# A change to a kernel

A Trainium2 kernel in raw Bass. Each change is traced through the code before it is run; then its result is given, and at the end why.

## The inputs

The reference program's inputs, by name, type and shape:

~~~text
x: float32 [32, 128, 128]
ctx_1024: float32 [32, 128, 128]
mask_BxS2_if1: int32 [32, 128]
mask_BxS2_ik1: int32 [32, 128]
L0_xattn_W0: float32 [128, 128]
L0_xattn_W1: float32 [128, 128]
L0_ffn_router_w: float32 [8, 128]
L0_ffn_w1: float32 [8, 512, 128]
L0_ffn_b1: float32 [8, 512]
L0_ffn_w2: float32 [8, 128, 512]
L0_ffn_b2: float32 [8, 128]
L1_xattn_Wq: float32 [128, 128]
L1_xattn_bq: float32 [128]
L1_xattn_Wk: float32 [128, 128]
L1_xattn_bk: float32 [128]
L1_xattn_Wv: float32 [128, 128]
L1_xattn_bv: float32 [128]
L1_xattn_Wp: float32 [128, 128]
L1_xattn_bp: float32 [128]
L1_ffn_router_w: float32 [8, 128]
L1_ffn_router_b: float32 [8]
L1_ffn_W: float32 [8, 128, 256]
L1_ffn_V: float32 [8, 128, 256]
L1_ffn_W_out: float32 [8, 256, 128]
L2_xattn_ln1_w: float32 [128]
L2_xattn_ln1_b: float32 [128]
L2_xattn_ln2_w: float32 [128]
L2_xattn_ln2_b: float32 [128]
L2_xattn_Wq: float32 [128, 1024]
L2_xattn_Wkv: float32 [128, 2048]
L2_xattn_Wo: float32 [1024, 128]
L2_ffn_gate_w: float32 [128, 8]
L2_ffn_gate_up_w: float32 [8, 128, 512]
L2_ffn_down_w: float32 [8, 256, 128]
L3_xattn_Wq_w: float32 [128, 128]
L3_xattn_Wq_b: float32 [128]
L3_xattn_Wk_w: float32 [128, 128]
L3_xattn_Wk_b: float32 [128]
L3_ffn_gate_w: float32 [128, 8]
L3_ffn_w1: float32 [8, 128, 512]
L3_ffn_b1: float32 [8, 512]
L3_ffn_w2: float32 [8, 512, 128]
L3_ffn_b2: float32 [8, 128]
~~~

## The kernel

This version passes the check below. Parts that the changes do not touch are left out, as marked.

~~~python
from contextlib import ExitStack
import concourse.bass as bass
from concourse import mybir
import numpy as np
ALU = mybir.AluOpType
ACT = mybir.ActivationFunctionType
AX = mybir.AxisListType
F32 = mybir.dt.float32
BF16 = mybir.dt.bfloat16
I32 = mybir.dt.int32
U32 = mybir.dt.uint32
F32R = mybir.dt.float32r
P = 128
B = 32
G = 4
NG = B // G
E = 8
H1 = 512
# ... lines 19 to 21 left out
FAR = 1.0e6
CAPACITY = 256
RSQRT_SEED = 1597463007.0
# ... lines 25 to 32 stand in the diff
    BIAS_AT[_n] = (_at, _w)
    _at += _w
BIAS_WIDTH = _at
ROUTER_B_AT = BIAS_WIDTH
BIAS_TOTAL = BIAS_WIDTH + P
# ... lines 38 to 40 left out
        self.counter, self.seen = counter, 0
# ... lines 42 to 49 left out
        self.counter.value = self.base + turns * len(self.names)
class Chain:
    def __init__(self, eng):
        self.eng = eng
    def link(self, ins=None):
        self.eng.drain()
class Counter:
    def __init__(self, sem):
        self.sem, self.value = sem, 0
# ... lines 59 to 65 left out
        self.PE, self.ACT, self.DVE, self.POOL = (Steps(c, n) for c, n in zip(counters, (pe, act, dve, pool)))
# ... lines 67 to 69 left out
def build(nc, A, out):
    with ExitStack() as top:
        names = set()
        def sb_in(ctx, name, shape, dt=F32):
            while name in names:
                name += "_"
            names.add(name)
            return ctx.enter_context(nc.sbuf_tensor(name, shape, dt))
        def sb(name, shape, dt=F32):
            return sb_in(top, name, shape, dt)
        def counter(name):
            return Counter(top.enter_context(nc.semaphore(name)))
        ps = top.enter_context(nc.psum_tensor("psum_banks", [P, 8, 512], F32))
        bank = [ps[:, i, :] for i in range(8)]
        X = sb("x_rows", [P, B, P])
        XN = sb("normed_rows", [P, B, P])
# ... lines 86 to 95 stand in the diff
        iota8 = sb("iota8", [P, E])
# ... lines 97 to 103 stand in the diff
        LG = sb("logits", [P, B, E])
        POS = sb("slots", [P, 2, B], U32)
        SOURCE = sb("source_rows", [P, TILES_TOP2], U32)
        WT = sb("mix_weights", [P, 2, B])
        tile_expert = sb("tile_expert", [1, TILES_TOP2], I32)
        iota_tile = sb("iota_tile", [P, TILES_TOP2])
        iota_slot = sb("iota_slot", [P, P])
# ... lines 111 to 113 left out
        ys = nc.dram_tensor("expert_rows", [TILES_TOP2 * P, P], F32).ap()
        bias_dram = nc.dram_tensor("bias_split", [3, BIAS_TOTAL], BF16).ap()
# ... lines 116 to 130 left out
        pe_done = counter("pe_done")
        act_done = counter("act_done")
# ... lines 133 to 135 left out
        rows_loaded = counter("rows_loaded")
# ... lines 137 to 141 left out
        rows_here = counter("rows_here")
        sorted_in = [counter(f"sorted_in{i}") for i in range(4)]
# ... lines 144 to 155 stand in the diff
        weights_a = counter("weights_a")
        weights_b = counter("weights_b")
# ... lines 158 to 162 left out
        def group(t, g):
            return t[:, bass.ds(g * G, G), :]
# ... lines 165 to 170 stand in the diff
        def group_rows(name, i, w):
            at = (i * W + w) * G
            return A[name][at:at + G].rearrange("t p d -> p t d")
        with ExitStack() as ph:
# ... lines 175 to 182 left out
            def _(pool):
                for c in stream_counters:
                    pool.drain().then_inc(c[3].sem, 1)
                pool.memset(ident[:, :], 0.0).then_inc(pool_done.sem, 1)
# ... lines 187 to 205 left out
            def _(dve):
                for c in stream_counters:
                    dve.drain().then_inc(c[2].sem, 1)
# ... lines 209 to 211 left out
            def _(pe):
                for c in stream_counters:
                    pe.drain().then_inc(c[0].sem, 1)
            @block.scalar
            def _(act):
                for c in stream_counters:
                    act.drain().then_inc(c[1].sem, 1)
                for w in range(W):
                    act.dma_start(group(CT, w), group_rows("ctx_1024", 0, w)).then_inc(ctx_loaded[w].sem, 16)
                act.dma_start(wsmall[:, 0, :], A["L0_xattn_W0"]).then_inc(first_weights.sem, 16)
                act.dma_start(wsmall[:, 1, :], A["L0_xattn_W1"]).then_inc(first_weights.sem, 16)
        dve_done.value, pool_done.value = 1, 4
# ... lines 224 to 226 left out
        def load_the_rest(sp, bsp, mbf, mraw):
            def load(dst, src, by_element=False, c=loaded):
                sp.dma_start(dst, src, allow_slow_non_contiguous=by_element).then_inc(c.sem, 16)
                c.value += 16
# ... lines 231 to 235 left out
            for name, width in BIAS_PARTS:
                at = BIAS_AT[name][0] // P
                src = A[name] if len(A[name].shape) == 1 else A[name].rearrange("e f -> (e f)")
                load(braw[:, at:at + width // P], src.rearrange("(p c) -> p c", p=P), c=split_raw)
# ... lines 240 to 246 stand in the diff
                load(wraw[:, i, :], A[name])
            load(router[:, 1, :], A["L1_ffn_router_w"].rearrange("e h -> h e"), True)
            load(router[:, 2, :], A["L2_ffn_gate_w"])
            load(router[:, 3, :], A["L3_ffn_gate_w"])
            for i, name in enumerate(("L3_xattn_Wq_b", "L3_xattn_Wk_b", "L2_xattn_ln1_w", "L2_xattn_ln1_b",
                                      "L2_xattn_ln2_w", "L2_xattn_ln2_b")):
                load(cols[:, i:i + 1], A[name].rearrange("(p a) -> p a", a=1))
            sp.wait_ge(bias_split_made.sem, 3)
            for k in range(3):
                for name, width in BIAS_PARTS + [("router_b", P)]:
                    at = BIAS_AT.get(name, (ROUTER_B_AT,))[0]
                    sp.dma_start(bias_dram[k, at:at + width].rearrange("(p c) -> p c", p=P),
                                 bsp[:, k, at // P:(at + width) // P]).then_inc(bias_stored.sem, 16)
            sp.wait_ge(masks_split_made.sem, 1)
# ... lines 261 to 272 stand in the diff
            bits = work[:, 2, :].bitcast(I32)
            ch.link(dve.tensor_scalar(sq, var, EPS, None, ALU.add))
            dve.tensor_scalar(half, sq, -0.5, None, ALU.mult)
            ch.link(dve.tensor_scalar(bits, sq.bitcast(I32), 1, None, ALU.logical_shift_right))
            ch.link(dve.tensor_scalar(rstd.bitcast(I32), bits, -1.0, RSQRT_SEED, ALU.mult, ALU.add))
            for _ in range(3):
                ch.link(dve.tensor_tensor(sq, rstd, rstd, ALU.mult))
                ch.link(dve.tensor_tensor(sq, sq, half, ALU.mult))
                ch.link(dve.scalar_tensor_tensor(rstd, sq, 1.5, rstd, ALU.add, ALU.mult))
        def norm_all(dve, ch, st, src, dst, signal, free=None, here=None):
# ... lines 283 to 309 left out
        def combine(dve, ch, g, slots):
            for k in range(slots):
                for j in range(G):
                    t = g * G + j
                    xt = flat(X[:, bass.ds(t, 1), :])
# ... lines 315 to 360 left out
        def tail_act(act, g, i, S, tl, turn_bank):
            act.wait_ge(S.pe.sem, S.PE.at(i, "turn_tail"))
            act.copy(flat(tl["turned"][:, :, :]), turn_bank[:, :]).then_inc(S.act.sem, S.ACT.tick("tail_turned"))
# ... lines 364 to 380 left out
        def attention_0():
            with ExitStack() as ph:
# ... lines 383 to 476 left out
                def _(act):
                    def body(w, i, S, t):
                        g, A_, B_ = i * W + w, t["A"], t["B"]
                        act.wait_ge(S.pe.sem, S.PE.at(i, "turn_ctx"))
                        act.copy(flat(group(CTT, g)), A_[:, :]).then_inc(S.act.sem, S.ACT.tick("ctx_turned"))
# ... lines 482 to 484 left out
                        act.copy(t["keys"][:, 1, :], A_[:, :]).then_inc(S.act.sem, S.ACT.tick("keys_kept"))
                        yield
                        for h in range(2):
                            act.wait_ge(S.pe.sem, S.PE.at(i, f"turn_u{h}"))
                            act.copy(flat(t["uT"][:, :, :]), B_[:, :]).then_inc(S.act.sem, S.ACT.tick(f"u_turned{h}"))
# ... lines 490 to 496 left out
                            act.copy(flat(t["probsT"]), B_[:, :]).then_inc(S.act.sem, S.ACT.tick(f"p_turned{h}"))
# ... lines 498 to 502 left out
                def _(dve):
                    ch = Chain(dve)
                    def body(w, i, S, t):
                        g, A_ = i * W + w, t["A"]
                        for h in range(2):
# ... lines 508 to 516 left out
                            for j in range(G):
                                dst, add = (t["u"][:, j, :], t["u"][:, j, :]) if h == 0 else (x_tile(g)(j), t["xu"][:, j, :])
# ... lines 519 to 529 left out
                        tail_norms(dve, ch, i, SS, st, T)
                        weave(tail_dve(dve, ch, i * W + w, i, SS[w], T[w]["tl"], T[w]["A"]) for w in range(W))
# ... lines 532 to 537 stand in the diff
                oh = sb_in(ph, "one_hot", [P, 2, B, E])
                ohb = sb_in(ph, "one_hot_bf", [P, B, E], BF16)
# ... lines 540 to 572 left out
                def _(pool):
                    def eight(i, s, first):
                        pool.wait_ge(tiles_marked.sem, i + (marked0 + 1))
                        pool.tensor_tensor(hot_tile[:, s, :, :], hot_tile[:, s, :, :].bitcast(F32),
                                           pair_row[:, :, :].rearrange("p b k -> p (b k)")[:, bass.ds(i * EIGHT, EIGHT)].unsqueeze(2).to_broadcast([P, EIGHT, n_tiles]),
                                           ALU.mult).then_inc(pairs_made.sem, 1)
                    eights(pool, eight)
                dv, pv, av = dve_done.value, pe_done.value, act_done.value
                @block.vector
                def _(dve):
# ... lines 583 to 595 left out
                    if top == 2:
                        dve.tensor_tensor(ohb[:, :, :], oh[:, 0, :, :], oh[:, 1, :, :], ALU.add).then_inc(dve_done.sem, 1)
                        dve.tensor_tensor(expo[:, :, 0], MX[:, :, 1], MX[:, :, 0], ALU.subtract).then_inc(dve_done.sem, 1)
                    else:
                        dve.tensor_copy(ohb[:, :, :], oh[:, 0, :, :]).then_inc(dve_done.sem, 1)
                        dve.tensor_tensor(expo[:, :, :], LG[:, :, :], MX[:, :, 0:1].to_broadcast([P, B, E]), ALU.subtract).then_inc(dve_done.sem, 1)
                    dve.wait_ge(pe_done.sem, pv + 1)
# ... lines 603 to 637 left out
                    ch.link(dve.scalar_tensor_tensor(slot_row[:, :], slot_tile[:, :], -float(P), slots, ALU.mult, ALU.add))
                    eights(dve, eight)
                    if not capacity:
                        ch.link(dve.tensor_tensor(tcmp[:, 0:n_tiles, :], iota_tile[0:1, 0:n_tiles].unsqueeze(2).to_broadcast([1, n_tiles, E]),
# ... lines 642 to 648 stand in the diff
                    if top == 2:
                        ch.link(dve.tensor_scalar(tmp[:, :, 0], expo[:, :, 1], 1.0, None, ALU.add))
                        ch.link(dve.reciprocal(WT[:, 0, :], tmp[:, :, 0]))
                        ch.link(dve.tensor_tensor(WT[:, 1, :], WT[:, 0, :], expo[:, :, 1], ALU.mult))
                        if capacity:
                            dve.tensor_tensor(WT[:, :, :], WT[:, :, :], keep[:, :, :], ALU.mult)
                    else:
                        ch.link(dve.tensor_reduce(tmp[:, :, 0], expo[:, :, :], AX.X, ALU.add))
                        dve.reciprocal(WT[:, 0, :], tmp[:, :, 0])
                @block.scalar
                def _(act):
                    act.wait_ge(dve_done.sem, dv + 2)
                    if top == 2:
                        act.activation(expo[:, :, 1], expo[:, :, 0], ACT.Exp).then_inc(act_done.sem, 1)
# ... lines 663 to 673 stand in the diff
                    pe.matmul(bank[0][:, 0:B * E], tri[:, :], ohb[:, :, :].rearrange("p b e -> p (b e)"), start=True, stop=True)
# ... lines 675 to 689 stand in the diff
                            ins = pe.matmul(bank[7][:, 0:n_tiles], hot_row[:, s, r, :], hot_tile[:, s, r, :], start=first and s == 0 and r == 0, stop=True, skip_group_check=True)
                        ins.then_inc(pairs_summed.sem, 1)
# ... lines 692 to 699 stand in the diff
        def experts(layer):
# ... lines 701 to 721 stand in the diff
                        for u in range(UNROLL):
                            step(q * UNROLL + (2 + u), (2 + u) % UNROLL)
                    for k in range(n_tiles - 2, n_tiles + 1):
                        step(k, k % UNROLL)
                def exists(j):
# ... lines 727 to 739 stand in the diff
                        if j >= 4:
                            pool.wait_ge(rows_turned.sem, j + (rows_turned.value - 3))
# ... lines 742 to 752 stand in the diff
                                pe.wait_ge(sorted_in[u].sem, sorted_in[u].value + 16 * (j // 4 + 1))
# ... lines 754 to 862 stand in the diff
        def gather_group(pool, g, top):
            for t in range(g * G, (g + 1) * G):
                for k in range(top):
                    dst = (XN, Y1)[k]
                    pool.indirect_dma_start(dst[:, t, :], None, ys, bass.IndirectOffsetOnAxis(ap=POS[:, k, t:t + 1], axis=0)).then_inc(gathered[g % 2].sem, 16)
# ... lines 868 to 872 left out
                c.value += 16 * G * top * NG // 2
            rows_here.value += NG
# ... lines 875 to 881 stand in the diff
                        (W2[:, 0:E * 256].rearrange("p (c d) -> p c d", d=P), A["L1_ffn_W_out"].rearrange("e (c p) d -> p (e c) d", p=P))]
            elif layer == 2:
# ... lines 884 to 890 stand in the diff
            done.value += 16 * len(srcs)
        def combine_and_store(top):
            with nc.Block() as block:
# ... lines 894 to 904 left out
                def _(sp):
                    with sp.Fori(0, NG) as g:
                        sp.wait_ge(combined.sem, g + 1)
                        sp.dma_start(out[bass.ds(g * G, G), :, :].rearrange("t p d -> p t d"), group(X, g)).then_inc(stored.sem, 16)
# ... lines 909 to 918 left out
        def attention_1(top_before):
            with ExitStack() as ph:
# ... lines 921 to 946 left out
                def _(dve):
# ... lines 948 to 952 left out
                    def soft_heads(i, S, t, src, name, at):
                        dst, red = t[name], t["red"]
                        dve.wait_ge(S.pe.sem, S.PE.at(i, name))
                        ch.link(dve.tensor_reduce(red[:, at, :], heads(src), AX.X, ALU.max))
                        dve.tensor_tensor(heads(dst), heads(src), wide(red[:, at, :]), ALU.subtract).then_inc(S.dve.sem, S.DVE.tick(f"{name}_less"))
# ... lines 958 to 961 left out
                        dve.tensor_tensor(heads(dst), heads(dst), wide(red[:, at + 1, :]), ALU.mult).then_inc(S.dve.sem, S.DVE.tick(f"{name}_soft"))
                        yield
                    def body(w, i, S, t):
# ... lines 965 to 968 left out
                        dve.tensor_tensor(t["kvm"][:, :, P:VX], B_[:, 0:G].unsqueeze(2).to_broadcast([P, G, 16]),
                                          blocks[:, P:VX].unsqueeze(1).to_broadcast([P, G, 16]), ALU.mult).then_inc(S.dve.sem, S.DVE.tick("kv_masked"))
# ... lines 971 to 975 left out
                        dve.tensor_tensor(o, o, t["q"], ALU.add).then_inc(S.dve.sem, S.DVE.tick("o"))
# ... lines 977 to 992 left out
                def _(act):
                    def body(w, i, S, t):
                        g, A_, B_ = i * W + w, t["A"], t["B"]
                        def keep(step, name, dst):
                            act.wait_ge(S.pe.sem, S.PE.at(i, step))
                            act.copy(flat(t[dst][:, :, :]), B_[:, :]).then_inc(S.act.sem, S.ACT.tick(name))
# ... lines 999 to 1017 left out
                def _(pe):
# ... lines 1019 to 1025 left out
                    def body(w, i, S, t):
# ... lines 1027 to 1029 left out
                        biased(A_, 1, t["ctx"], wsmall[:, 3, :]).then_inc(S.pe.sem, S.PE.tick("k"))
                        biased(B_, 2, t["ctx"], wsmall[:, 4, :]).then_inc(S.pe.sem, S.PE.tick("v"))
# ... lines 1032 to 1037 left out
                        biased(A_, 0, t["uT"], wsmall[:, 2, :]).then_inc(S.pe.sem, S.PE.tick("q"))
# ... lines 1039 to 1057 left out
                        yield
                        pe.wait_ge(S.act.sem, S.ACT.at(i, "o_turned"))
                        biased(A_, 3, t["uT"], wsmall[:, 5, :]).then_inc(S.pe.sem, S.PE.tick("proj"))
                        yield
                        yield from tail_pe(pe, i, S, t["tl"], 1, B_, A_)
                    with pe.Fori(0, TURNS) as i:
                        weave(body(w, i, SS[w], T[w]) for w in range(W))
                close_streams(SS, ctx=True)
# ... lines 1066 to 1072 stand in the diff
                T = [{"u": sb_in(ph, "u_rows2", [P, G, P]), "c": sb_in(ph, "ctx_normed", [P, G, P]),
                      "A": bank[2 * w], "B": bank[2 * w + 1]} for w in range(W)]
# ... lines 1075 to 1098 left out
                def _(pe):
                    def body(w, i, S, t):
                        for src, b_, step, normed in (("c", t["A"], "turn_c", "c"), ("u", t["B"], "turn_l", "l")):
                            pe.wait_ge(S.dve.sem, S.DVE.at(i, normed))
                            pe.wait_ge(S.act.sem, turn_before(S.ACT, i))
                            turn_group(pe, b_, tile_in(t[src])).then_inc(S.pe.sem, S.PE.tick(step))
# ... lines 1105 to 1108 left out
                def _(act):
                    def body(w, i, S, t):
                        for b_, dst, step, kept, at in ((t["A"], 0, "turn_c", "c_kept", 2), (t["B"], P, "turn_l", "l_kept", 4)):
                            act.wait_ge(S.pe.sem, S.PE.at(i, step))
                            act.activation(KVT[:, bass.ds((i * W + w) * G, G), dst:dst + P], b_[:, :].rearrange("p (j d) -> p j d", d=P), ACT.Identity, scale=cols[:, at:at + 1],
                                           bias=cols[:, at + 1:at + 2]).then_inc(S.act.sem, S.ACT.tick(kept))
# ... lines 1115 to 1119 left out
        def attention_2():
            with ExitStack() as ph:
                wqk = carve(SETA2, 2048, [P, HEADS, P])
                wvo = carve(flat(Y1[:, :, :]), 2048, [P, HEADS, P])
                raw = {"q_k_v": flat(Y1[:, 0:24, :]), "o": flat(XN[:, 24:32, :])}
# ... lines 1125 to 1135 left out
                with nc.Block() as block:
                    p0, a0 = pe_done.value, act_done.value
                    @block.sync
                    def _(sp):
                        sp.dma_start(raw["q_k_v"][:, 0:INNER], A["L2_xattn_Wq"]).then_inc(weights_x.sem, 16)
                        sp.dma_start(raw["q_k_v"][:, INNER:3 * INNER], A["L2_xattn_Wkv"]).then_inc(weights_x.sem, 16)
                        sp.dma_start(raw["o"].rearrange("p (c d) -> p c d", d=P), A["L2_xattn_Wo"].rearrange("(c p) d -> p c d", p=P)).then_inc(weights_x.sem, 16)
                    @block.tensor
                    def _(pe):
                        pe.wait_ge(weights_x.sem, 48)
                        for k in range(6):
                            for c in range(4):
                                ins = pe.transpose(bank[k][:, c * P:(c + 1) * P], raw["q_k_v"][:, (4 * k + c) * P:(4 * k + c + 1) * P], ident[:, :])
                            ins.then_inc(pe_done.sem, 1)
                        pe.wait_ge(act_done.sem, a0 + 6)
                        for k in range(8):
# ... lines 1152 to 1158 left out
                            ins.then_inc(pe_done.sem, 1)
                    @block.scalar
                    def _(act):
                        for k in range(6):
                            act.wait_ge(pe_done.sem, p0 + k + 1)
                            act.copy(turned[:, k * 512:(k + 1) * 512], bank[k][:, :]).then_inc(act_done.sem, 1)
                        for k in range(8):
                            act.wait_ge(pe_done.sem, p0 + 6 + k + 1)
                            dst = (wqk if k < 4 else wvo)[:, :, :].rearrange("p (q i r) d -> p q i r d", q=2, r=2)[:, k % 4 // 2, :, k % 2, :]
# ... lines 1168 to 1179 left out
                PARTS = ((0, 0), (0, 1), (1, 0))
# ... lines 1181 to 1202 left out
                def _(pool):
                    def copy(b, s):
                        y = flat(KVT[:, bass.ds(b, 1), :])
                        pool.tensor_copy(yparts[:, 2 * s, :], y)
                        pool.tensor_copy(flat(ycopy[:, :, :]), y)
                        pool.drain()
                        pool.tensor_tensor(yparts[:, 2 * s + 1, :], y, yparts[:, 2 * s, :].bitcast(F32), ALU.subtract).then_inc(pool_done.sem, 1)
# ... lines 1210 to 1216 left out
                def pe_step(pe, b, s, u, m):
                    par = u % 2
                    b2, u2 = batch_unit(b, u, 2)
# ... lines 1220 to 1275 left out
                def act_step(act, b, s, u, m):
# ... lines 1277 to 1290 left out
                    if there(m + 2):
                        act.wait_ge(dve_done.sem, at(D, m, "max"))
                        for h in range(4):
                            ins = act.activation(probs[:, par, h, :], bank[S_BANKS[par] + h // 2][:, (h % 2) * 256:(h % 2 + 1) * 256], ACT.Exp,
                                                 bias=nmax[:, par, h:h + 1], accum_out=sums[:, par, h:h + 1])
                    signal(act, ACs, act_done, "exp", ins)
                    keep(m - 1, "mixed", Z_BANK, flat(mixed[:, (u + 1) % 2, :, :]), "mixed_kept")
                def add_rows(dve, b, m):
                    dve.wait_ge(pe_done.sem, at(PEs, m - 1, "out"))
                    xt = flat(X[:, bass.ds(b - 1, 1), :])
# ... lines 1301 to 1366 left out
        def attention_3(top_before):
            SCALE = float(P) ** -0.5
            with ExitStack() as ph:
# ... lines 1370 to 1445 left out
                def _(dve):
                    ch = Chain(dve)
                    def body(w, i, S, t):
# ... lines 1449 to 1457 left out
                        for j in range(G):
                            xt = x_tile(g)(j)
# ... lines 1460 to 1502 left out
~~~

## The check

Each version is built for the chip and then run in the instruction-level simulator with its race detector on. The run must end, and the outputs must be finite and agree with the reference within bounds. A version can fail by a data race, a semaphore race, a deadlock, NaN or inf, wrong values, a read of memory that it has not written, or a refusal by the build. The simulator fills memory that was never written with NaN and refuses most reads of bytes that still belong to an earlier tile.

## Change 1, to the kernel above

~~~diff
--- before.py
+++ after.py
@@ -25,8 +25,8 @@
 TILES_TOP2 = (2 * B * P + E * (P - 1)) // P + 1
 TILES_TOP1 = (B * P + E * (P - 1)) // P + 1
 TILES_CAP = E * CAPACITY // P
-BIAS_PARTS = [("L0_ffn_b1", E * H1), ("L3_ffn_b1", E * H1), ("L0_ffn_b2", E * P), ("L3_ffn_b2", E * P),
-              ("L1_xattn_bq", P), ("L1_xattn_bk", P), ("L1_xattn_bv", P), ("L1_xattn_bp", P)]
+HB = H1 + H1 // P
+BIAS_PARTS = [("L1_xattn_bq", P), ("L1_xattn_bk", P), ("L1_xattn_bv", P), ("L1_xattn_bp", P)]
 BIAS_AT = {}
 _at = 0
 for _n, _w in BIAS_PARTS:
@@ -86,10 +86,10 @@
         Y1 = sb("gathered_rows", [P, B, P])
         CT = sb("ctx_rows", [P, B, P])
         CTT = sb("ctx_turned", [P, B, P])
-        SETA1 = sb("expert_w1_a", [P, E * H1])
+        SETA1 = sb("expert_w1_a", [P, E * HB])
         SETA2 = sb("expert_w2_a", [P, E * H1])
-        SETB = sb("expert_w_b", [P, 2 * E * H1])
-        SETB1, SETB2 = SETB[:, 0:E * H1], SETB[:, E * H1:2 * E * H1]
+        SETB = sb("expert_w_b", [P, E * HB + E * H1])
+        SETB1, SETB2 = SETB[:, 0:E * HB], SETB[:, E * HB:E * HB + E * H1]
         ident = sb("ident", [P, P])
         tri = sb("tri", [P, P], BF16)
         ones = sb("ones", [P, P], BF16)
@@ -97,7 +97,8 @@
         blocks = sb("head_blocks", [P, P + 16])
         wsmall = sb("wsmall", [P, 8, P])
         router = sb("router", [P, 4, E])
-        rows3 = sb("bias_rows", [3, 2 * E * P + 4 * P + P], BF16)
+        rows3 = sb("bias_rows", [3, 4 * P + P], BF16)
+        late_b1 = sb("expert_b1_late", [P, E * H1 // P])
         cols = sb("bias_cols", [P, 6])
         MX = sb("top_logits", [P, B, E])
         IX = sb("top_experts", [P, B, E])
@@ -144,12 +145,12 @@
         expert_out = [counter(f"expert_out{i}") for i in range(4)]
         rows_turned = counter("rows_turned")
         hidden_made = counter("hidden_made")
-        hidden_turned = counter("hidden_turned")
         expert_made = counter("expert_made")
         rows_turned_kept = counter("rows_turned_kept")
         gates_kept = counter("gates_kept")
+        weights_placed = counter("weights_placed")
+        b2_loaded = counter("b2_loaded")
         hidden_kept = counter("hidden_kept")
-        hidden_turned_kept = counter("hidden_turned_kept")
         expert_kept = counter("expert_kept")
         combined = counter("combined")
         stored = counter("stored")
@@ -165,6 +166,7 @@
         def flat(ap):
             return ap.rearrange("p a d -> p (a d)")
         wraw = Y1[:, 0:6, :]
+        b1raw = flat(Y1[0:2 * E * H1 // P, 6:7, :])
         NBC = BIAS_TOTAL // P
         braw = sb("bias_raw", [P, NBC])
         mask_i = flat(XN[0:1, :, :]).bitcast(I32)
@@ -240,7 +242,10 @@
             load(braw[0:E, NBC - 1:NBC], A["L1_ffn_router_b"].rearrange("(e a) -> e a", a=1), c=split_raw)
             for m, name in enumerate(("mask_BxS2_if1", "mask_BxS2_ik1")):
                 load(mraw[:, m, :], A[name].rearrange("b (q c) -> (b q) c", c=B), c=split_raw)
-            sp.dma_start(SETB1[:, :].rearrange("p (c h) -> p c h", h=P), A["L0_ffn_w1"].rearrange("e (c p) h -> p (e c) h", p=P)).then_inc(weights_b.sem, 16)
+            for i, name in enumerate(("L0_ffn_b1", "L3_ffn_b1")):
+                n = E * H1 // P
+                load(b1raw[i * n:(i + 1) * n, :], A[name].rearrange("e (c f) -> (e c) f", f=P))
+            sp.dma_start(SETB1[:, 0:E * H1].rearrange("p (c h) -> p c h", h=P), A["L0_ffn_w1"].rearrange("e (c p) h -> p (e c) h", p=P)).then_inc(weights_b.sem, 16)
             sp.dma_start(SETB2[:, :].rearrange("p (e f) -> p e f", e=E), A["L0_ffn_w2"].rearrange("e h f -> h e f")).then_inc(weights_b.sem, 16)
             for i, name in enumerate(("L1_xattn_Wq", "L1_xattn_Wk", "L1_xattn_Wv", "L1_xattn_Wp",
                                       "L3_xattn_Wq_w", "L3_xattn_Wk_w")):
@@ -261,12 +266,10 @@
             sp.dma_start(mask_dram[1, :].rearrange("(p c) -> p c", p=P), mbf[:, 1, :]).then_inc(bias_stored.sem, 16)
             bias_stored.value = 16 * (3 * (len(BIAS_PARTS) + 1) + 1)
             sp.wait_ge(bias_stored.sem, bias_stored.value)
-            at = BIAS_AT["L0_ffn_b2"][0]
-            sp.dma_start(rows3[:, :], bias_dram[:, at:at + 2 * E * P + 5 * P]).then_inc(rows_loaded.sem, 16)
+            sp.dma_start(rows3[:, :], bias_dram[:, :]).then_inc(rows_loaded.sem, 16)
             sp.wait_ge(loaded.sem, loaded.value)
         rows_loaded.value, weights_b.value = 16, 32
-        R_B2 = {"L0": 0, "L3": E * P}
-        R_SMALL = 2 * E * P
+        R_SMALL = 0
         R_ROUTER = R_SMALL + 4 * P
         def norm_scales(ch, dve, var, rstd, work):
             half, sq = work[:, 0, :], work[:, 1, :]
@@ -532,6 +535,7 @@
                 close_streams(SS, ctx=True)
         attention_0()
         EIGHT = 8
+        TURNED = 19
         def route(layer, top, capacity):
             n_tiles = {0: TILES_TOP2, 1: TILES_CAP, 2: TILES_TOP2, 3: TILES_TOP1}[layer]
             with ExitStack() as ph:
@@ -642,7 +646,7 @@
                                                   small[0:1, 1, :].unsqueeze(1).to_broadcast([1, n_tiles, E]), ALU.is_ge))
                         ch.link(dve.tensor_reduce(tsum[:, 0:n_tiles], tcmp[:, 0:n_tiles, :], AX.X, ALU.add))
                         dve.tensor_scalar(tile_expert[:, 0:n_tiles], tsum[:, 0:n_tiles], float(E - 1), None, ALU.min)
-                    dve.wait_ge(pe_done.sem, pv + 2 + (18 if layer == 0 else 0))
+                    dve.wait_ge(pe_done.sem, pv + 2 + (TURNED if layer == 0 else 0))
                     dve.tensor_copy(SOURCE[:, 0:n_tiles], bank[7][:, 0:n_tiles])
                     dve.wait_ge(act_done.sem, av + 1)
                     ch.link()
@@ -663,11 +667,17 @@
                     else:
                         act.activation(expo[:, :, :], expo[:, :, :], ACT.Exp).then_inc(act_done.sem, 1)
                     if layer == 0:
-                        for i in range(18):
+                        for i in range(TURNED):
                             act.wait_ge(pe_done.sem, pv + 2 + i)
-                            n = 256 if i == 17 else 512
-                            dst = (SETA1, SETA2, flat(wsmall[:, 2:8, :]))[i // 8]
-                            act.copy(dst[:, (i % 8) * 512:(i % 8) * 512 + n], bank[2 + i % 6][:, 0:n]).then_inc(act_done.sem, 1)
+                            if i == 18:
+                                n = E * H1 // P
+                                act.copy(SETA1[:, :].rearrange("p (e f) -> p e f", f=HB)[:, :, H1:HB],
+                                         bank[2 + i % 6][:, 0:n].rearrange("p (e c) -> p e c", e=E))
+                                act.copy(late_b1[:, :], bank[2 + i % 6][:, n:2 * n]).then_inc(act_done.sem, 1)
+                            else:
+                                n, step = 256 if i == 17 else 512, HB if i < 8 else 512
+                                dst = (SETA1, SETA2, flat(wsmall[:, 2:8, :]))[i // 8]
+                                act.copy(dst[:, (i % 8) * step:(i % 8) * step + n], bank[2 + i % 6][:, 0:n]).then_inc(act_done.sem, 1)
                 @block.tensor
                 def _(pe):
                     pe.wait_ge(dve_done.sem, dv + 1)
@@ -675,15 +685,19 @@
                     pe.matmul(bank[1][:, 0:B * E], ones[:, :], ohb[:, :, :].rearrange("p b e -> p (b e)"), start=True, stop=True).then_inc(pe_done.sem, 1)
                     if layer == 0:
                         pe.wait_ge(weights_b.sem, weights_b.value)
-                        for i in range(18):
+                        for i in range(TURNED):
                             if i >= 6:
                                 pe.wait_ge(act_done.sem, av + 2 + i - 6)
-                            raw = (SETB1, SETB2, flat(wraw[:, :, :]))[i // 8]
-                            for j in range(2 if i == 17 else 4):
-                                c = (i % 8) * 4 + j
-                                ins = pe.transpose(bank[2 + i % 6][:, j * P:(j + 1) * P], raw[:, c * P:(c + 1) * P], ident[:, :])
+                            if i == 18:
+                                n = 2 * E * H1 // P
+                                ins = pe.transpose(bank[2 + i % 6][:, 0:n], b1raw[:, :], ident[0:n, 0:n])
+                            else:
+                                raw = (SETB1, SETB2, flat(wraw[:, :, :]))[i // 8]
+                                for j in range(2 if i == 17 else 4):
+                                    c = (i % 8) * 4 + j
+                                    ins = pe.transpose(bank[2 + i % 6][:, j * P:(j + 1) * P], raw[:, c * P:(c + 1) * P], ident[:, :])
                             ins.then_inc(pe_done.sem, 1)
-                        pe.wait_ge(act_done.sem, av + 2 + 17)
+                        pe.wait_ge(act_done.sem, av + 2 + TURNED - 1)
                     def eight(i, s, first):
                         pe.wait_ge(pairs_made.sem, i + (pairs0 + 1))
                         for r in range(EIGHT):
@@ -692,8 +706,8 @@
                     eights(pe, eight)
                     pe.drain().then_inc(pe_done.sem, 1)
             dve_done.value += 2
-            pe_done.value += 2 + (18 if layer == 0 else 0)
-            act_done.value += 1 + (18 if layer == 0 else 0)
+            pe_done.value += 2 + (TURNED if layer == 0 else 0)
+            act_done.value += 1 + (TURNED if layer == 0 else 0)
             rows_stored.value += 16
             for c in (tiles_marked, pairs_made, pairs_summed):
                 c.value += PAIRS // EIGHT
@@ -701,21 +715,29 @@
             n_tiles = {0: TILES_TOP2, 1: TILES_CAP, 2: TILES_TOP2, 3: TILES_TOP1}[layer]
             W1, W2 = (SETA1, SETA2) if layer in (0, 2) else (SETB1, SETB2)
             gated = layer in (1, 2)
+            fixed = layer == 1
             NC = 2 if gated else 4
+            WIDE = H1 if gated else HB
+            PARTS = 2 if gated else 4
             UNROLL = 4
             with ExitStack() as ph:
                 xr = sb_in(ph, "tile_rows", [P, 4, P])
                 xt = sb_in(ph, "tile_turned", [P, 2, P])
-                hid = sb_in(ph, "hidden", [P, 2, NC * P])
-                gat = sb_in(ph, "gate", [P, 2, 256])
-                hidT = sb_in(ph, "hidden_turned_sb", [P, 2, NC * P])
+                w1 = sb_in(ph, "tile_w1", [P, UNROLL, WIDE])
+                gat = sb_in(ph, "gate", [P, 2, 2 * P])
+                hidT = sb_in(ph, "hidden", [P, 2, NC * P])
                 yo = sb_in(ph, "expert_rows_sb", [P, 4, P])
-                b1 = sb_in(ph, "expert_b1", [3, E * H1], BF16)
-                b1_here = rows_loaded.value + 16
+                b2 = sb_in(ph, "expert_b2", [P, E * P])
                 block = ph.enter_context(nc.Block())
+                b2_here = b2_loaded.value + 16
+                weights_here = {0: None, 1: weights_b, 2: weights_a, 3: weights_b}[layer]
                 def tile_of(rows, j):
                     return rows.rearrange("(t p) d -> t p d", p=P)[bass.ds(j, 1), :, :].rearrange("a p d -> (a p) d")
                 def run(eng, step):
+                    if fixed:
+                        for k in range(-2, n_tiles + 1):
+                            step(k, k % UNROLL)
+                        return
                     for k in range(-2, 2):
                         step(k, k % UNROLL)
                     with eng.Fori(0, (n_tiles - 4) // UNROLL) as q:
@@ -727,13 +749,28 @@
                     return not isinstance(j, int) or 0 <= j < n_tiles
                 def beyond(j, n):
                     return not isinstance(j, int) or j >= n
+                def expert_of(eng, j):
+                    if fixed:
+                        return j // 2
+                    return eng.value_load(tile_expert[0:1, bass.ds(j, 1)], min_val=0, max_val=E - 1)
                 @block.sync
                 def _(sp):
                     if not gated:
-                        at, width = BIAS_AT[f"L{layer}_ffn_b1"]
-                        sp.dma_start(b1[:, :], bias_dram[:, at:at + width]).then_inc(rows_loaded.sem, 16)
+                        sp.dma_start(b2[:, :], A[f"L{layer}_ffn_b2"].rearrange("(o e) f -> o (e f)", o=1).to_broadcast([P, E * P])).then_inc(b2_loaded.sem, 16)
                     if layer in (0, 2):
                         load_expert_weights(sp, layer + 1)
+                    def store(j, s):
+                        sp.wait_ge(expert_kept.sem, j + (expert_kept.value + 1))
+                        sp.dma_start(tile_of(ys, j), yo[:, s, :]).then_inc(expert_out[s].sem, 16)
+                    if fixed:
+                        for j in range(n_tiles):
+                            store(j, j % UNROLL)
+                    else:
+                        with sp.Fori(0, n_tiles // UNROLL) as q:
+                            for u in range(UNROLL):
+                                store(q * UNROLL + u, u)
+                    for s in range(4):
+                        sp.wait_ge(expert_out[s].sem, expert_out[s].value + 16 * (n_tiles // 4))
                 @block.gpsimd
                 def _(pool):
                     for j in range(n_tiles):
@@ -742,11 +779,8 @@
                         pool.indirect_dma_start(xr[:, j % 4, :], None, xn, bass.IndirectOffsetOnAxis(ap=SOURCE[:, j:j + 1], axis=0)).then_inc(sorted_in[j % 4].sem, 16)
                 @block.tensor
                 def _(pe):
-                    if not gated:
-                        pe.wait_ge(rows_loaded.sem, b1_here)
-                    if layer:
-                        done = weights_a if layer == 2 else weights_b
-                        pe.wait_ge(done.sem, done.value)
+                    if weights_here:
+                        pe.wait_ge(weights_here.sem, weights_here.value)
                     def turn_rows(j, u):
                         if exists(j):
                             if isinstance(j, int):
@@ -754,109 +788,100 @@
                             else:
                                 pe.wait_ge(sorted_in[u].sem, (j - u) * 4 + (sorted_in[u].value + 16))
                             pe.transpose(bank[u % 2][:, 0:P], xr[:, u, :], ident[:, :]).then_inc(rows_turned.sem, 1)
-                    def expert_of(j):
-                        if layer == 1 or not exists(j):
-                            return None
-                        return pe.value_load(tile_expert[0:1, bass.ds(j, 1)], min_val=0, max_val=E - 1)
-                    def hidden(j, u, e):
+                    def hidden(j, u):
                         if exists(j):
-                            if layer == 1:
-                                off = (j // 2) * H1 if isinstance(j, int) else (j - u % 2) * (H1 // 2)
-                            else:
-                                off = e * H1
                             pe.wait_ge(rows_turned_kept.sem, j + (rows_turned_kept.value + 1))
+                            if not fixed:
+                                pe.wait_ge(weights_placed.sem, j + (weights_placed.value + 1))
                             out_ = bank[2 + u % 2]
-                            ins = pe.matmul(out_[:, :], xt[:, u % 2, :], W1[:, bass.ds(off, H1)], start=True, stop=gated)
-                            if not gated:
-                                ins = pe.matmul(out_[:, :], ones[0:3, :], b1[:, bass.ds(off, H1)], start=False, stop=True)
-                            ins.then_inc(hidden_made.sem, 1)
-                    def turn_hidden(j, u):
+                            for n in range(4):
+                                c = (n + 2) % 4 if fixed else n
+                                w = W1[:, (j // 2) * H1 + c * P:(j // 2) * H1 + (c + 1) * P] if fixed else w1[:, u, c * P:(c + 1) * P]
+                                ins = pe.matmul(out_[:, c * P:(c + 1) * P], w, xt[:, u % 2, :], start=True, stop=True)
+                                if PARTS == 4 or n % 2:
+                                    ins.then_inc(hidden_made.sem, 1)
+                    def rows_out(j, u):
                         if exists(j):
+                            off = expert_of(pe, j) * (NC * P)
                             pe.wait_ge(hidden_kept.sem, j + (hidden_kept.value + 1))
-                            for c in range(NC):
-                                ins = pe.transpose(bank[4 + u % 2][:, c * P:(c + 1) * P], hid[:, u % 2, c * P:(c + 1) * P], ident[:, :])
-                            ins.then_inc(hidden_turned.sem, 1)
-                    def rows_out(j, u, e):
-                        if exists(j):
-                            if layer == 1:
-                                off = (j // 2) * NC * P if isinstance(j, int) else (j - u % 2) * (NC * P // 2)
-                            else:
-                                off = e * (NC * P)
-                            pe.wait_ge(hidden_turned_kept.sem, j + (hidden_turned_kept.value + 1))
                             if beyond(j, 2):
                                 pe.wait_ge(expert_kept.sem, j + (expert_kept.value - 1))
                             out_ = bank[6 + u % 2]
                             for c in range(NC):
                                 ins = pe.matmul(out_[:, 0:P], hidT[:, u % 2, c * P:(c + 1) * P], W2[:, bass.ds(off + c * P, P)],
-                                                start=(c == 0), stop=(gated and c == NC - 1))
-                            if not gated:
-                                ins = pe.matmul(out_[:, 0:P], ones[0:3, :], rows3[:, bass.ds(e * P + R_B2[f"L{layer}"], P)], start=False, stop=True)
+                                                start=(c == 0), stop=(c == NC - 1))
                             ins.then_inc(expert_made.sem, 1)
                     def step(k, u):
-                        if u == 2:
-                            known.clear()
                         turn_rows(k + 2, (u + 2) % 4)
-                        hidden(k + 1, (u + 1) % 4, known[(u + 1) % 4] if (u + 1) % 4 in known else expert_of(k + 1))
-                        if u in (2, 3):
-                            known[(u + 3) % 4] = expert_of(k - 1)
-                        if u != 1:
-                            known[(u + 2) % 4] = expert_of(k + 2)
-                        turn_hidden(k, u)
-                        rows_out(k - 1, (u + 3) % 4, known[(u + 3) % 4] if (u + 3) % 4 in known else expert_of(k - 1))
-                    known = {}
+                        hidden(k + 1, (u + 1) % 4)
+                        rows_out(k, u)
                     run(pe, step)
+                def slot_is_free(eng, j, s):
+                    if isinstance(j, int):
+                        if j >= 4:
+                            eng.wait_ge(expert_out[s].sem, expert_out[s].value + 16 * (j // 4))
+                    else:
+                        eng.wait_ge(expert_out[s].sem, (j - s) * 4 + expert_out[s].value)
                 @block.scalar
                 def _(act):
-                    def store(j, s):
+                    def step(k, u):
+                        j, s = k + 1, (u + 1) % 4
                         if exists(j):
-                            act.wait_ge(expert_kept.sem, j + (expert_kept.value + 1))
-                            act.dma_start(tile_of(ys, j), yo[:, s, :]).then_inc(expert_out[s].sem, 16)
-                    def step(k, u):
-                        store(k - 2, (u + 2) % 4)
-                        j, s = k + 1, (u + 1) % 2
-                        if exists(j):
-                            act.wait_ge(hidden_made.sem, j + (hidden_made.value + 1))
                             if gated:
-                                half = 256 if layer == 1 else 0
-                                act.activation(gat[:, s, :], bank[2 + s][:, half:half + 256], ACT.Silu).then_inc(gates_kept.sem, 1)
+                                half = 2 * P if fixed else 0
+                                act.wait_ge(hidden_made.sem, j * PARTS + (hidden_made.value + 1))
+                                act.activation(gat[:, s % 2, :], bank[2 + s % 2][:, half:half + 2 * P], ACT.Silu).then_inc(gates_kept.sem, 1)
                             else:
-                                act.activation(hid[:, s, :], bank[2 + s][:, :], ACT.Gelu).then_inc(hidden_kept.sem, 1)
+                                for c in range(NC):
+                                    act.wait_ge(hidden_made.sem, j * PARTS + (hidden_made.value + 1 + c))
+                                    ins = act.activation(hidT[:, s % 2, c * P:(c + 1) * P], bank[2 + s % 2][:, c * P:(c + 1) * P], ACT.Gelu, bias=w1[:, s, H1 + c:H1 + c + 1])
+                                ins.then_inc(hidden_kept.sem, 1)
+                        j, s = k - 1, (u + 3) % 4
+                        if gated and exists(j):
+                            act.wait_ge(expert_made.sem, j + (expert_made.value + 1))
+                            slot_is_free(act, j, s)
+                            act.copy(yo[:, s, :], bank[6 + s % 2][:, 0:P]).then_inc(expert_kept.sem, 1)
                     run(act, step)
-                    store(n_tiles - 1, 3)
-                    for s in range(4):
-                        act.wait_ge(expert_out[s].sem, expert_out[s].value + 16 * (n_tiles // 4))
                 @block.vector
                 def _(dve):
+                    if weights_here:
+                        dve.wait_ge(weights_here.sem, weights_here.value)
+                    if layer == 3:
+                        dve.tensor_copy(W1[:, :].rearrange("p (e f) -> p e f", f=HB)[:, :, H1:HB], late_b1[:, :].rearrange("p (e c) -> p e c", e=E))
+                        dve.drain()
+                    if not gated:
+                        dve.wait_ge(b2_loaded.sem, b2_here)
                     def step(k, u):
-                        j, s = k + 2, u % 2
+                        j, s = k - 1, (u + 3) % 4
+                        if not gated and exists(j):
+                            off = expert_of(dve, j) * P
+                            dve.wait_ge(expert_made.sem, j + (expert_made.value + 1))
+                            slot_is_free(dve, j, s)
+                            dve.tensor_tensor(yo[:, s, :], bank[6 + s % 2][:, 0:P], b2[:, bass.ds(off, P)], ALU.add).then_inc(expert_kept.sem, 1)
+                        j, s = k + 2, (u + 2) % 4
                         if exists(j):
+                            if not fixed:
+                                off = expert_of(dve, j) * WIDE
                             dve.wait_ge(rows_turned.sem, j + (rows_turned.value + 1))
-                            dve.tensor_copy(xt[:, s, :], bank[s][:, 0:P]).then_inc(rows_turned_kept.sem, 1)
+                            dve.tensor_copy(xt[:, s % 2, :], bank[s % 2][:, 0:P]).then_inc(rows_turned_kept.sem, 1)
+                            if not fixed:
+                                dve.tensor_copy(w1[:, s, :], W1[:, bass.ds(off, WIDE)]).then_inc(weights_placed.sem, 1)
                         j, s = k + 1, (u + 1) % 2
                         if gated and exists(j):
                             dve.wait_ge(gates_kept.sem, j + (gates_kept.value + 1))
-                            half = 0 if layer == 1 else 256
-                            dve.tensor_tensor(hid[:, s, :], bank[2 + s][:, half:half + 256], gat[:, s, :], ALU.mult).then_inc(hidden_kept.sem, 1)
-                        j, s = k, u % 2
-                        if exists(j):
-                            dve.wait_ge(hidden_turned.sem, j + (hidden_turned.value + 1))
-                            dve.tensor_copy(hidT[:, s, :], bank[4 + s][:, 0:NC * P]).then_inc(hidden_turned_kept.sem, 1)
-                        j, s = k - 1, (u + 3) % 4
-                        if exists(j):
-                            dve.wait_ge(expert_made.sem, j + (expert_made.value + 1))
-                            if isinstance(j, int):
-                                if j >= 4:
-                                    dve.wait_ge(expert_out[s].sem, expert_out[s].value + 16 * (j // 4))
-                            else:
-                                dve.wait_ge(expert_out[s].sem, (j - s) * 4 + expert_out[s].value)
-                            dve.tensor_copy(yo[:, s, :], bank[6 + s % 2][:, 0:P]).then_inc(expert_kept.sem, 1)
+                            dve.wait_ge(hidden_made.sem, j * PARTS + (hidden_made.value + 2))
+                            half = 0 if fixed else 2 * P
+                            dve.tensor_tensor(hidT[:, s, :], bank[2 + s][:, half:half + 2 * P], gat[:, s, :], ALU.mult).then_inc(hidden_kept.sem, 1)
                     run(dve, step)
-            for c in (rows_turned, hidden_made, hidden_turned, expert_made, rows_turned_kept, hidden_kept, hidden_turned_kept, expert_kept):
+            for c in (rows_turned, expert_made, rows_turned_kept, hidden_kept, expert_kept):
                 c.value += n_tiles
+            hidden_made.value += PARTS * n_tiles
             if gated:
                 gates_kept.value += n_tiles
             else:
-                rows_loaded.value += 16
+                b2_loaded.value += 16
+            if not fixed:
+                weights_placed.value += n_tiles
             for s in range(4):
                 sorted_in[s].value += 16 * (n_tiles // 4)
                 expert_out[s].value += 16 * (n_tiles // 4)
@@ -875,7 +900,7 @@
         def load_expert_weights(sp, layer):
             W1, W2 = (SETA1, SETA2) if layer in (0, 2) else (SETB1, SETB2)
             done = weights_a if layer in (0, 2) else weights_b
-            w1v = W1[:, :].rearrange("p (e f) -> p e f", e=E)
+            w1v = W1[:, 0:E * H1].rearrange("p (e f) -> p e f", e=E)
             if layer == 1:
                 srcs = [(w1v[:, :, 0:256], A["L1_ffn_W"].rearrange("e d f -> d e f")),
                         (w1v[:, :, 256:512], A["L1_ffn_V"].rearrange("e d f -> d e f")),
@@ -884,7 +909,7 @@
                 srcs = [(w1v, A["L2_ffn_gate_up_w"].rearrange("e d f -> d e f")),
                         (W2[:, 0:E * 256].rearrange("p (c d) -> p c d", d=P), A["L2_ffn_down_w"].rearrange("e (c p) d -> p (e c) d", p=P))]
             else:
-                srcs = [(w1v, A["L3_ffn_w1"].rearrange("e d f -> d e f")),
+                srcs = [(W1[:, :].rearrange("p (e f) -> p e f", f=HB)[:, :, 0:H1], A["L3_ffn_w1"].rearrange("e d f -> d e f")),
                         (W2[:, :].rearrange("p (c d) -> p c d", d=P), A["L3_ffn_w2"].rearrange("e (c p) d -> p (e c) d", p=P))]
             for dst, src in srcs:
                 sp.dma_start(dst, src).then_inc(done.sem, 16)
@@ -1066,7 +1091,7 @@
                 close_gathers(top_before)
         HEADS, HD = 16, 64
         INNER = HEADS * HD
-        KVT = SETB[:, :].rearrange("p (b k) -> p b k", k=2 * P)
+        KVT = SETB[:, 0:B * 2 * P].rearrange("p (b k) -> p b k", k=2 * P)
         def attention_2_norms(top_before):
             with ExitStack() as ph:
                 SS = streams(pe=["turn_c", "turn_l"], act=["c_kept", "l_kept"], dve=["c", "l"], tail=False)
~~~

### Trace

1. The hunks, in order.
   - Constants: `HB` = 512+4 = 516; BIAS_PARTS keeps four names, so BIAS_TOTAL = 640.
   - Buffers: SETA1 is 4128 wide, SETB 8224, `rows3` [3, 640]; `late_b1` [P, 32] is new.
   - Counters: the hidden_turned pair goes; `weights_placed` and `b2_loaded` arrive.
   - `b1raw` is Y1 rows 0:64, slot 6, and gets two loads.
   - `rows3` is loaded from all of `bias_dram`.
   - route: 19 turns; the last goes to SETA1 columns 512:516 of each expert and to `late_b1`.
   - experts: rewritten (transposed hidden, `w1` copies, `b2` added by DVE, stores on SP).
   - `load_expert_weights` and KVT: new slices.

2. Bias layout. The four widths of 128 start at 0, 128, 256, 384; the router part is at 512. `R_SMALL = 0` and `R_ROUTER = 512` agree with that. `rows3` and `bias_dram[:, :]` are both [3, 640]. Who waits for the `rows3` DMA? The removed `pe.wait_ge(rows_loaded.sem, b1_here)` covered it, and the printed end of `load_the_rest` waits only on `loaded`. The opening PE lines of attention_1 are left out, so this stays undecided.

3. Route turns. At i=18 PE writes bank 2+18%6 = 2 and waits for `av + 2 + 12`, which is the copy of i=12, the previous user of bank 2. The transpose takes [64,128] with `ident[0:64,0:64]` and gives [128,64]. Column e*4+c holds b1[e, c*128+p], so "p (e c)" lands correctly; columns 32:64 go to `late_b1`. Counts: PE makes 1+19+1 = 21, and DVE waits for pv+2+19 = pv+21. ACT makes 1+19, and PE waits for av+2+18 = av+20. For i=7 the destination is 7*516 = 3612 to 4124, inside 4128. The b1raw loads count on `loaded` and are awaited like wraw. These close.

4. Space in experts. Old bytes per partition: 2048+1024+4096+2048+4096+2048+8192 = 23552. New: 2048+1024+8256+2048+4096+2048+4096 = 23616. `rows3` gives back 4096, against 384 for the wider sets and `late_b1`. Space closes.

5. Weight views. Layers 0 and 3 read `W1` at e*516, filled with stride HB. Layers 1 and 2 use stride 512, matching `w1v = W1[:, 0:E * H1]`. For layer 3, DVE waits for weights_b, copies `late_b1` into 512:516 and drains before the first `w1` copy. KVT is SETB[:, 0:8192], inside 8224.

6. Slots in experts, middle step k=6. PE turns tile 8, makes hidden(7), then rows_out(6). May DVE overwrite `w1` slot 0 (tile 4) with tile 8 while ACT still reads its bias column? At step 6 DVE first waits for expert_made of tile 5; rows_out(5) waited for hidden_kept of tile 5, which ACT made after tile 4. In layer 2 only PE reads `w1`, and the transpose of tile 8 follows hidden(4); the Trainium skill's TensorE page states that matmuls complete in program order. The `xt` slot of tile 8 was last read by hidden(6), before that transpose. Both close.

7. Other reuse. `hidT` slot 1 for tile 7 was read by rows_out(5), issued before hidden(7), whose signal ACT waits for. Bank 3 for tile 7 was read for tile 5, and rows_out(5) waited for hidden_kept. Bank 7 for tile 7 waits for expert_kept of tile 5. `yo` slot s waits for expert_out at 16*(j//4), so tile 4 waits for 16. These hold in first, middle and last trips; with n = 72, 16, 72, 40 the tail starts at slot 2.

8. Progress. At k=-2 PE turns tile 0 and DVE keeps it and places `w1`. At k=-1 PE makes hidden(0); ACT activates tile 0 in its step -1. PE rows_out(0) at k=0 finds hidden_kept 1. At the last trip k=n only the output of tile n-1 remains, and SP stores it. No cycle appears.

9. Signals inside one hidden tile, layer 0, tile 0. All four matmuls write `out_ = bank[2 + u % 2]`, that is bank 2, at columns 0:128, 128:256, 256:384, 384:512. With PARTS = 4 each carries `ins.then_inc(hidden_made.sem, 1)`. ACT does `act.wait_ge(hidden_made.sem, j * PARTS + (hidden_made.value + 1 + c))`: for c=0 it waits for 1 only, then reads bank 2 columns 0:128.
   At value 1, PE's next instruction is the matmul into columns 128:256 of the same bank. Is there a wait on PE between chunks? The loop over n holds none; both waits precede it. So the ACT read of chunk 0 and the PE write of chunk 1 are unordered.

10. Do disjoint columns excuse this? The Trainium skill's PSUM page says TensorE writing and ScalarE reading the same bank and quadrant at once is a collision even at disjoint columns, and that the guard must be by bank and quadrant. Both accesses span all 128 partitions, and the parity is equal on both sides (u%2 against s%2), so it is the same bank. The old code signalled once per tile, after the whole bank was written.

11. Layer 1 repeats the shape. The order c = 2,3,0,1 signals after n=1; ACT waits for j*2+1 and runs Silu on columns 256:512 while PE writes chunks 0 and 1 of that bank. Layer 2 reads columns 0:256 while PE writes chunks 2 and 3. DVE waits for j*2+2 and gates_kept, so its own read is ordered. Layer 3 behaves as layer 0.

12. Values. Each chunk is `start=True, stop=True`, so clearing the bank's written-bits costs nothing: no group accumulates across chunks. Layer 1 gates chunks 2,3 and multiplies by 0,1; layer 2 does the reverse, matching the loaded order. `b2` is broadcast over partitions and sliced at e*128. The numbers would come out right if the accesses did not meet.

13. Weighing. The `rows3` wait rests on unseen lines. The bank sharing is in printed lines, occurs in every layer from the first tile, and no semaphore closes it: a per-chunk signal releases ACT into a bank that PE is still filling. The forecast is a PSUM bank conflict between PE and ACT in `experts(0)`, reported as a race. What remains for a pass is that the detector might judge PSUM by bytes and not by bank.

Verdict before the run: it fails with a data race (chance of passing: 27 in 100).

### Result

The version failed with a data race.

~~~text
PsumBankConflict: PSUM bank conflict (core 0): Activation READ(psum_banks) and the earlier PE WRITE(psum_banks) both use PSUM bank 2, partitions 0-31, and nothing orders them: the earlier instruction is PE instruction #527 and engine Activation is only synchronized with PE instructions through #524.
Prior Instruction I-2130 :  PE Matmult out=[dt.float32@psum_banks_set+1408:[[4096, 128], [1, 128]]] in=[dt.float32@tile_turned_set:[[256, 128], [1, 128]], dt.float32@tile_w1_set+384:[[2064, 128], [1, 128]]] start_tensor_calc=True stop_tensor_calc=True tile_size=(128, 128) tile_position=(0, 0)  update:S[hidden_made]++1
Current Instruction I-2539 : ACT Activation wait:S[hidden_made]>=1 out=[dt.float32@hidden_set:[[1024, 128], [1, 128]]] in=[dt.float32@psum_banks_set+1024:[[4096, 128], [1, 128]], dt.float32@tile_w1_set+512:[[2064, 128], [1, 1]], 1, 0] func=ActivationFunctionType.Gelu 
~~~

## Trying a fix

Steps 9 and 11 found it. PE #527 writes `psum_banks_set+1408`, chunk 3 of bank 2 (1024 + 384); `hidden_made>=1` orders ACT only through #524, chunk 0. ACT has to wait for `PARTS` signals per tile, in the Gelu branch and equally in the Silu branch.

~~~diff
--- before.py
+++ after.py
@@ -830,9 +830,9 @@
                             if gated:
                                 half = 2 * P if fixed else 0
-                                act.wait_ge(hidden_made.sem, j * PARTS + (hidden_made.value + 1))
+                                act.wait_ge(hidden_made.sem, j * PARTS + (hidden_made.value + PARTS))
                                 act.activation(gat[:, s % 2, :], bank[2 + s % 2][:, half:half + 2 * P], ACT.Silu).then_inc(gates_kept.sem, 1)
                             else:
+                                act.wait_ge(hidden_made.sem, j * PARTS + (hidden_made.value + PARTS))
                                 for c in range(NC):
-                                    act.wait_ge(hidden_made.sem, j * PARTS + (hidden_made.value + 1 + c))
                                     ins = act.activation(hidT[:, s % 2, c * P:(c + 1) * P], bank[2 + s % 2][:, c * P:(c + 1) * P], ACT.Gelu, bias=w1[:, s, H1 + c:H1 + c + 1])
                                 ins.then_inc(hidden_kept.sem, 1)
~~~

The last signal of a tile follows its last matmul, so ACT reads a finished bank; the next write to it comes after `rows_out` has waited for `hidden_kept`. Signal counts and space stay as they were, and PE issues all four chunks without waiting for ACT, so no cycle arises. The main risk is a second fault hidden so far, likely the wait for `rows3` that step 2 left undecided. Chance of passing: 75 in 100.

The patched version failed with a semaphore race.

~~~text
SemaphoreRace: The program ends on core 0 but no engine of the core is ordered after these semaphore increments. Wait for each on core 0 before the program ends (a plain Pool drain also waits for Pool's own DMAs):
  semaphore $141 rows_loaded: SP (I-189) (incremented it to 16)
~~~

### A second try, on top of the first

The bank conflict is gone, so the first cause held and its patch closed it; a second fault that it hid now shows, the one step 2 left undecided. `rows_loaded` is raised to 16 by the SP load `sp.dma_start(rows3[:, :], bias_dram[:, :])`. The kernel before the change had PE wait for `rows_loaded` at `b1_here`, 16 + 16 = 32 in layer 0, which also counted this load. The change dropped that wait together with the `b1` load; the message says that no engine is ordered after the increment. A wait for 16 is needed before the program ends. SP is the right place: there it already waits for `loaded`, whose buffers, such as `wraw`, are read in later blocks with no further printed wait, so the end of the block likely orders the other engines too.

~~~diff
--- before.py
+++ after.py
@@ -268,4 +268,5 @@
             sp.wait_ge(bias_stored.sem, bias_stored.value)
             sp.dma_start(rows3[:, :], bias_dram[:, :]).then_inc(rows_loaded.sem, 16)
+            sp.wait_ge(rows_loaded.sem, 16)
             sp.wait_ge(loaded.sem, loaded.value)
         rows_loaded.value, weights_b.value = 16, 32
~~~

The only printed increment of `rows_loaded` is this load's 16, so the wait is met exactly and SP is ordered after it. SP has already waited for `bias_stored`, so nothing that the load needs is behind the new wait, and no other count or space changes. The message names a single semaphore. The remaining risk is a wrong value, or later engines not being ordered after SP. Chance of passing: 90 in 100.

The patched version passed the check.

The patched version passed, in the simulator and not on a chip. Both waits cure their faults. The first gives up ACT starting on a tile before PE has filled it; the signals of chunks 0 to 2 remain, though the Gelu branch now needs only the last. The runs did not test the Silu hunk alone. That the end of the block orders PE after SP was inferred from `wraw`; the run accepts it. The second message concerns the program's end, not a read of `rows3`.

## Why change 1 failed

The bank rule of step 10 decides the first fault: TensorE may not write a PSUM bank and quadrant while ScalarE reads it, disjoint columns included. Before the change one `hidden_made` increment followed the last matmul into the bank, so ACT could not enter early. A chip is harmed as well where the two accesses meet in time: it can raise `PSUM_COLLISION`, and the colliding read mostly returns wrong data.

The second rule is the one the message states: some engine must be ordered after a DMA's increment before the program ends, by a wait or, for Pool's own DMAs, also by a plain Pool drain. By the DMA page of the Trainium skill, only the full count of 16 means that all its data has landed. `b1_here` protected the `rows3` load before the change, because its total could be reached only with both loads complete. Removing the `b1` load was sound, but the shared wait went with it. Without one, no engine is ordered after the increment before the program ends.

The trace in hindsight. The forecast was right. Step 9 decided it, with step 10 supplying the bank rule. Step 9 names chunks 0 and 1; the message names chunk 0 against chunk 3, which the same missing order allows. Step 11's cases in layers 1, 2 and 3 were not run to a message, but the repair covers them too.

Step 13's doubt, that the detector might judge PSUM by bytes, is settled: it judges by bank and partitions.

Step 2's doubt about `rows3` was justified. With the bank conflict gone, the next run reported `rows_loaded` as waited for by no engine, so the left-out lines held no such wait. The removed wait deserved more weight in step 13. Step 3's waits for `b1raw` rest partly on left-out lines; the patched version passed with them unchanged.

To carry over. When a change splits one completion signal into several so that a reader can start earlier, check that the pieces still to be written lie in another PSUM bank or quadrant than the piece already released; disjoint columns are not enough. When a change removes a wait together with its load, check which other loads that wait's count also covered.
